# A change to a kernel

A Trainium2 kernel in raw Bass. Each change is traced through the code before it is run; then its result is given, and at the end why.

## The inputs

The reference program's inputs, by name, type and shape:

~~~text
x: float32 [4, 1024, 512]
cond_2048: float32 [4, 1024]
cond_1024: float32 [4, 512]
L0_cond_norm1_g: float32 [512]
L0_cond_norm1_b: float32 [512]
L0_cond_norm2_g: float32 [512]
L0_cond_norm2_b: float32 [512]
L0_cond_Wx: float32 [1024, 512]
L0_cond_bx: float32 [1024]
L0_cond_Wz: float32 [1024, 512]
L0_cond_bz: float32 [1024]
L0_cond_Wf: float32 [512, 1024]
L0_cond_bf: float32 [512]
L0_cond_Wada: float32 [1536, 1024]
L0_cond_bada: float32 [1536]
L0_cond_Wc1: float32 [1024, 1024]
L0_cond_bc1: float32 [1024]
L0_cond_Wc2: float32 [1024, 1024]
L0_cond_bc2: float32 [1024]
L0_cond_Wdbc1: float32 [96, 1024]
L0_cond_Wdt1: float32 [1024, 64]
L0_cond_bdt1: float32 [1024]
L0_cond_Alog1: float32 [1024, 16]
L0_cond_Dp1: float32 [1024]
L0_cond_Wdbc2: float32 [96, 1024]
L0_cond_Wdt2: float32 [1024, 64]
L0_cond_bdt2: float32 [1024]
L0_cond_Alog2: float32 [1024, 16]
L0_cond_Dp2: float32 [1024]
~~~

## The kernel

This version passes the check below. Parts that the changes do not touch are left out, as marked.

~~~python
import concourse.bass as bass
from concourse import mybir
from contextlib import ExitStack
fp32 = mybir.dt.float32
ALU = mybir.AluOpType
ACT = mybir.ActivationFunctionType
B, S, D, E, N, R = 4, 1024, 512, 1024, 16, 64
P = 128
TC = 512
NC = B * S // TC
DT = D // P
ET = E // P
KE = E // P
TB = TC // P
NG = 4
GR = N // NG
RD = R + 2 * N
# ... lines 18 to 24 stand in the diff
class Count:
    def __init__(self, b, i, per_b, per_i, c):
        self.b, self.i, self.per_b, self.per_i, self.c = b, i, per_b, per_i, c
    def __add__(self, o):
        if isinstance(o, int):
            return Count(self.b, self.i, self.per_b, self.per_i, self.c + o)
        return Count(self.b, self.i, self.per_b + o.per_b, self.per_i + o.per_i, self.c + o.c)
    def __sub__(self, o):
        return self + o * -1
    def __mul__(self, k):
        return Count(self.b, self.i, self.per_b * k, self.per_i * k, self.c * k)
    __rmul__ = __mul__
    def value(self):
        assert self.c >= 0 and self.per_b >= 0 and self.per_i >= 0
        v = self.c
        if self.per_i:
            v = self.i * self.per_i + v
        if self.per_b:
            v = self.b * self.per_b + v
        return v
def value(x):
    return x if isinstance(x, int) else x.value()
def setup_kernel(nc, t, scratch):
    with ExitStack() as ctx:
        def sb(name, shape):
            return ctx.enter_context(nc.sbuf_tensor(name, shape, fp32))
        def sem(name):
            return ctx.enter_context(nc.semaphore(name))
        gate = t["gate"]
        ident = t["ident"]
        xn2 = sb("xn2", [P, NC * TB, D])
        wada = xn2[:, 0:24, :].rearrange("p a d -> p (a d)").rearrange("p (k m) -> p k m", k=KE)
        wz = sb("wz", [P, KE, D])
        gs = sb("gs", [P, B, 2, D])
        wct = sb("wct", [P, 2, KE, P])
        wcz = sb("wcz", [P, 2, D])
        wczt = sb("wczt", [P, 2, D])
        xin = sb("xin", [P, 2, TB, D])
# ... lines 63 to 68 left out
        par = sb("par", [P, 2, ET, NP_])
# ... lines 70 to 83 left out
        c_in, wada_in, rows_in, fold_in, cols_in = (sem(n) for n in
                                                    ("c_in", "wada_in", "rows_in", "fold_in", "cols_in"))
        wct_in = [sem(f"wct_in{j}") for j in range(2)]
        id_ready, gs_out, gs_in, par_out = (sem(n) for n in ("id_ready", "gs_out", "gs_in", "par_out"))
        cc_step, silu_ready, ada_mm, row_step, par_ready = (sem(n) for n in (
            "cc_step", "silu_ready", "ada_mm", "row_step", "par_ready"))
        gate_ready, fold_mm, wcz_ready, bcz_ready, wczt_mm, wczt_ready = (sem(n) for n in (
            "gate_ready", "fold_mm", "wcz_ready", "bcz_ready", "wczt_mm", "wczt_ready"))
        proj_ready, bias_ready, bias_mm = (sem(n) for n in ("proj_ready", "bias_ready", "bias_mm"))
        wcz_out = [sem(f"wcz_out{j}") for j in range(2)]
        x_in = [sem(f"x_in{j}") for j in range(2)]
        stats_step, ve_ready, rs_ready, n0_ready, n1_ready, x1_ready, xsk_ready, n2_ready, xsk_out = (
            sem(n) for n in ("stats_step", "ve_ready", "rs_ready", "n0_ready", "n1_ready", "x1_ready",
                             "xsk_ready", "n2_ready", "xsk_out"))
        xnt_mm, xnt_ready, dbc_mm, dbo_ready = (sem(n) for n in (
            "xnt_mm", "xnt_ready", "dbc_mm", "dbo_ready"))
        xnt_out = [sem(f"xnt_out{j}") for j in range(2)]
        dbo_out = [sem(f"dbo_out{j}") for j in range(2)]
# ... lines 102 to 104 left out
        def _(sp):
            sp.dma_start(ct[:], t["cT"]).then_inc(c_in, 16)
            for n, (src, m) in enumerate((("g1", 0), ("b1", 0), ("bada", 0), ("bada", 1))):
                sp.dma_start(rows[:, n, :], t[src][m * D:(m + 1) * D].partition_broadcast(B)).then_inc(rows_in, 16)
# ... lines 109 to 111 left out
            sp.dma_start(par[:], t["par"]).then_inc(fold_in, 16)
# ... lines 113 to 115 left out
            def gain_round_trip():
                sp.wait_ge(row_step, 4)
                sp.dma_start(scratch["gs"], rows[:, 4:6, :]).then_inc(gs_out, 16)
                sp.wait_ge(gs_out, 16)
                sp.dma_start(gs[:].rearrange("p b m d -> p (b m d)"),
                             scratch["gs"].rearrange("b m d -> (b m d)").partition_broadcast(P)).then_inc(gs_in, 16)
            for f in range(NF):
# ... lines 123 to 127 left out
                if f >= 3:
                    g = f - 3
                    sp.wait_ge(wczt_ready, g + 1)
                    sp.dma_start(scratch["wz"][g], wczt[:, g % 2, :]).then_inc(wcz_out[g % 2], 16)
            for g in range(NF - 3, NF):
                sp.wait_ge(wczt_ready, g + 1)
                sp.dma_start(scratch["wz"][g], wczt[:, g % 2, :]).then_inc(wcz_out[g % 2], 16)
            sp.wait_ge(par_ready, 2)
            sp.wait_ge(bcz_ready, NF)
            sp.dma_start(scratch["par"].rearrange("f p n -> p f n"),
                         par[:].rearrange("p a e n -> p (a e) n")).then_inc(par_out, 16)
            for c in range(NC):
                for r in ([c, NC] if c == NC - 2 else [c]):
                    if r == c:
                        sp.wait_ge(xnt_ready, DT * (c + 1))
                    sp.dma_start(scratch["xn"][r], xnt[:, c % 2]).then_inc(xnt_out[c % 2], 16)
                for d in range(2):
                    sp.wait_ge(dbo_ready, 2 * c + d + 1)
                    for r in ([c, NC] if c == NC - 2 else [c]):
                        sp.dma_start(scratch["dl"][d, r], dbo[0:R, d, :]).then_inc(dbo_out[d], 16)
                        sp.dma_start(scratch["bc"][d, r], dbo[R:RD, d, :]).then_inc(dbo_out[d], 16)
# ... lines 149 to 154 left out
        def _(pool):
            nc.gpsimd.memset(mhalf[:], -0.5)
            nc.gpsimd.memset(ident[:], 0.0).then_inc(id_ready, 1)
# ... lines 158 to 164 left out
            with pool.Fori(0, NC // 2) as b:
                for k in range(2):
                    c = 2 * b + k
                    for half in range(2):
                        pool.wait_ge(ve_ready, 2 * c + half + 1)
                        nc.gpsimd.tensor_tensor(rs[:], ve[:], mhalf[:], ALU.pow).then_inc(rs_ready, 1)
                        if half == 0:
                            for j in range(TB):
                                pool.wait_ge(n1_ready, TB * c + j + 1)
                                nc.gpsimd.tensor_tensor(xin[:, k, j, :], xin[:, k, j, :], shift[:],
                                                        ALU.add).then_inc(x1_ready, 1)
# ... lines 176 to 181 left out
                    pool.dma_start(scratch["xs"][c], xsk[:]).then_inc(xsk_out, 16)
# ... lines 183 to 188 left out
        def _(act):
# ... lines 190 to 192 left out
            nc.scalar.activation(cc[:], cc[:], ACT.Exp, scale=-1.0).then_inc(cc_step, 1)
            act.wait_ge(cc_step, 2)
            nc.scalar.activation(cc[:], cc[:], ACT.Ln, bias=1.0).then_inc(cc_step, 1)
            act.wait_ge(cc_step, 3)
            nc.scalar.activation(cc[:], cc[:], ACT.Exp, scale=-1.0).then_inc(cc_step, 1)
            act.wait_ge(fold_in, 64)
            nc.scalar.activation(par[:, :, :, PA:PA + N].rearrange("p a e n -> p (a e) n"),
                                 par[:, :, :, PA:PA + N].rearrange("p a e n -> p (a e) n"),
                                 ACT.Exp).then_inc(par_ready, 1)
            for f in range(NF + 1):
                if f < NF:
# ... lines 204 to 206 left out
                    nc.scalar.activation(wcz[:, f % 2, :], ps[f % 2][:], ACT.Copy).then_inc(wcz_ready, 1)
                    act.wait_ge(bias_mm, f + 1)
                    bcz = par[:, f // ET, f % ET, PBZ:PBZ + 1]
                    nc.scalar.activation(bcz, ps[4][:, f:f + 1], ACT.Identity, bias=bcz).then_inc(bcz_ready, 1)
                if f >= 1:
# ... lines 212 to 214 left out
                    nc.scalar.activation(wczt[:, (f - 1) % 2, :], ps[2 + (f - 1) % 2][:], ACT.Copy).then_inc(wczt_ready, 1)
            act.wait_ge(cols_in, 64)
            for c in range(NC):
# ... lines 218 to 220 left out
                for d in range(DT):
                    act.wait_ge(xnt_mm, DT * c + d + 1)
                    nc.scalar.activation(xnt[:, c % 2, d, :], ps[d][:], ACT.Identity, scale=cols[:, 0, d:d + 1],
                                         bias=cols[:, 1, d:d + 1]).then_inc(xnt_ready, 1)
        @block.vector
        def _(dve):
            dve.wait_ge(c_in, 16)
            nc.vector.tensor_scalar(cc[:], ct[:], LOW, None, ALU.max).then_inc(cc_step, 1)
            dve.wait_ge(cc_step, 4)
            nc.vector.tensor_tensor(ct[:], ct[:], cc[:], ALU.mult).then_inc(silu_ready, 1)
            dve.wait_ge(par_ready, 1)
            nc.vector.tensor_scalar(par[:, :, :, PA:PA + N].rearrange("p a e n -> p (a e) n"),
                                    par[:, :, :, PA:PA + N].rearrange("p a e n -> p (a e) n"),
                                    -1.0, None, ALU.mult).then_inc(par_ready, 1)
            dve.wait_ge(ada_mm, 3)
            dve.wait_ge(rows_in, 64)
            nc.vector.scalar_tensor_tensor(out=rows[:, 3, :], in0=ps[1][0:B, :], scalar=1.0, in1=rows[:, 3, :],
                                           op0=ALU.add, op1=ALU.add).then_inc(row_step, 1)
            nc.vector.tensor_tensor(rows[:, 2, :], ps[0][0:B, :], rows[:, 2, :], ALU.add).then_inc(row_step, 1)
            dve.wait_ge(row_step, 2)
            nc.vector.tensor_tensor(rows[:, 4, :], rows[:, 0, :], rows[:, 3, :], ALU.mult)
            nc.vector.tensor_tensor(rows[:, 1, :], rows[:, 1, :], rows[:, 3, :], ALU.mult).then_inc(row_step, 1)
            dve.wait_ge(row_step, 3)
            nc.vector.tensor_tensor(rows[:, 5, :], rows[:, 1, :], rows[:, 2, :], ALU.add).then_inc(row_step, 1)
            dve.wait_ge(cols_in, 64)
            for d in range(DT):
                nc.vector.tensor_scalar(gate[:, :, d], ps[7][:, d * B:(d + 1) * B], cols[:, 2, d:d + 1], None,
                                        ALU.add).then_inc(gate_ready, 1)
            dve.wait_ge(gs_in, 16)
            def normalise(c, b, k):
                for half in range(2):
# ... lines 252 to 262 left out
                    nc.vector.tensor_scalar(ve[:], mv[:, :, 1], EPS, None, ALU.add).then_inc(ve_ready, 1)
                    dve.wait_ge(rs_ready, 2 * c + half + 1)
                    for j in range(TB):
                        if half == 0:
                            nc.vector.tensor_scalar(xin[:, k, j, :], xin[:, k, j, :], mv[:, j, 0:1], rs[:, j:j + 1],
                                                    ALU.subtract, ALU.mult).then_inc(n0_ready, 1)
                        else:
                            nc.vector.tensor_scalar(xn2[:, bass.ds(TB * c + j, 1), :], xin[:, k, j, :], mv[:, j, 0:1],
                                                    rs[:, j:j + 1], ALU.subtract, ALU.mult).then_inc(n2_ready, 1)
                    if half == 0:
                        for j in range(TB):
                            dve.wait_ge(n0_ready, TB * c + j + 1)
                            nc.vector.tensor_tensor(xin[:, k, j, :], xin[:, k, j, :], gs[:, bass.ds(b, 1), 0, :],
                                                    ALU.mult).then_inc(n1_ready, 1)
# ... lines 277 to 280 left out
            for d in range(2):
                dve.wait_ge(wczt_mm, ET * (d + 1))
                nc.vector.tensor_copy(wproj[:, d].rearrange("p a r -> p (a r)"), ps[5 + d][:, 0:DT * RD]).then_inc(proj_ready, 1)
            nc.vector.tensor_copy(dbias[:], ps[7][0:RD, 32:34]).then_inc(bias_ready, 1)
            dve.wait_ge(bias_ready, 1)
            for c in range(NC):
                for d in range(2):
# ... lines 288 to 290 left out
                    nc.vector.tensor_scalar(dbo[:, d, :], ps[4 + d][0:RD, :], dbias[:, d:d + 1], None,
                                            ALU.add).then_inc(dbo_ready, 1)
        @block.tensor
        def _(pe):
# ... lines 295 to 325 left out
            pe.wait_ge(gate_ready, DT)
# ... lines 327 to 343 left out
            for c in range(NC):
                pe.wait_ge(n2_ready, TB * (c + 1))
                for d in range(DT):
                    if c >= 1:
                        pe.wait_ge(xnt_ready, DT * (c - 1) + d + 1)
                    for j in range(TB):
                        last = nc.tensor.matmul(ps[d][:, j * P:(j + 1) * P], xn2[:, TB * c + j, d * P:(d + 1) * P],
                                                ident[:], start=True, stop=True, is_transpose=True)
                    last.then_inc(xnt_mm, 1)
                pe.wait_ge(xnt_ready, DT * (c + 1))
                pe.wait_ge(proj_ready, 2)
                for d in range(2):
                    if c >= 1:
                        pe.wait_ge(dbo_ready, 2 * (c - 1) + d + 1)
                    for k in range(DT):
                        last = nc.tensor.matmul(ps[4 + d][0:RD, :], wproj[:, d, k, :], xnt[:, c % 2, k, :],
                                                start=(k == 0), stop=(k == DT - 1))
                    last.then_inc(dbc_mm, 1)
def ssm_kernel(nc, t, scratch):
    with ExitStack() as ctx:
        def sb(name, shape):
            return ctx.enter_context(nc.sbuf_tensor(name, shape, fp32))
        def sem(name):
            return ctx.enter_context(nc.semaphore(name))
        gate, ident = t["gate"], t["ident"]
        bcb = sb("bcb", [P, 2, GR, NG, TC])
        decay = sb("decay", [P, 2, NG, TC])
        state = sb("state", [P, GR, NG, TC])
        xn = sb("xn", [P, 2, DT, TC])
# ... lines 373 to 408 stand in the diff
                    return Count(b, i, per_b, per_i if n in (1, 2) else 0, c)
                self.b, self.s = count(1, 0, 0), s
                self.first, self.last = n == 0, n == ET - 1
                self.j = n % 2
                self.backward = s >= 2
                tile = count(0, 2, n)
                pair = count(0, 1, n // 2)
# ... lines 416 to 431 stand in the diff
            with eng.Fori(0, B) as b:
                for s in range(SEGS):
                    unit(Unit(b, s, None, 0))
                    with eng.Fori(0, (ET - 2) // 2) as i:
                        unit(Unit(b, s, i, 1))
                        unit(Unit(b, s, i, 2))
# ... lines 438 to 443 stand in the diff
            def load_unit(j, tile):
                sp.dma_start(wzs[:, j, :], scratch["wz"][tile]).then_inc(unit_in[j], 16)
                sp.dma_start(wdt[:, j, :], t["wdtT"][tile]).then_inc(unit_in[j], 16)
                sp.dma_start(par[:, j, :], scratch["par"][tile]).then_inc(unit_in[j], 16)
            def load_tokens(chunk, s):
                sp.dma_start(xn[:, s % 2], scratch["xn"][chunk]).then_inc(xn_in[s % 2], 16)
                sp.dma_start(dl[:, s % 2, :], scratch["dl"][s // 2, chunk]).then_inc(xn_in[s % 2], 16)
            def load_row_group(which, chunk, s, g):
                rows = scratch["bc"][s // 2, chunk, N * which + NG * g:N * which + NG * (g + 1), :]
                sp.dma_start(bcb[:, which, g].rearrange("p n t -> p (n t)"),
                             rows.rearrange("n t -> (n t)").partition_broadcast(P)
                             ).then_inc((b_in, c_in)[which][g], 16)
            load_unit(0, 0)
            load_tokens(0, 0)
            for g in range(GR):
                for which in range(2):
# ... lines 460 to 481 stand in the diff
                if x.last:
                    for g in range(GR):
                        for which, used in ((0, dbu_ready), (1, prod_ready)):
                            sp.wait_ge(used, value(GR * x.q + g + 1))
# ... lines 486 to 499 stand in the diff
                sp.wait_ge(c_in[g], 16 * (SEGS * B + 1))
# ... lines 501 to 536 stand in the diff
                        pe.wait_ge(y_read, value(x.q + 1))
                        for k in range(TB):
                            nc.tensor.matmul(yps[x.j][:, k * P:(k + 1) * P], ud[:, x.j, k * P:(k + 1) * P], ident[:],
                                             start=(k == 0), stop=False, is_transpose=True, skip_group_check=True)
                    pe.wait_ge(prod_ready, value(GR * x.q + g + 1))
                    for n in range(NG):
                        for k in range(TB):
                            last = nc.tensor.matmul(yps[x.j][:, k * P:(k + 1) * P], state[:, g, n, k * P:(k + 1) * P],
# ... lines 545 to 564 stand in the diff
                            last = nc.tensor.matmul(ops[d][:, k * P:(k + 1) * P], xskip[:, k, d * P:(d + 1) * P],
                                                    ident[:], start=(k == 0), stop=False, is_transpose=True,
# ... lines 567 to 589 stand in the diff
                    if g == 0:
                        act.wait_ge(delta_ready, value(x.q + 1))
                    act.wait_ge(scanned, value(GR * x.q + g + 1))
                    for n in range(NG):
                        m = NG * g + n
# ... lines 595 to 633 stand in the diff
                                            du[:, x.j:x.j + 1, :].broadcast_to([P, NG, TC]),
                                            ALU.mult).then_inc(dbu_ready, 1)
            units(pool, unit)
        @block.vector
# ... lines 638 to 672 stand in the diff
                                                   in1=res[:, d, :], op0=ALU.mult, op1=ALU.add).then_inc(res_ready, 1)
# ... lines 674 to 721 stand in the diff
def build(nc, t):
    with ExitStack() as ctx:
        scratch = {
            "gs": nc.dram_tensor("gs_s", (B, 2, D), fp32).ap(),
            "wz": nc.dram_tensor("wz_s", (2 * ET, P, D), fp32).ap(),
            "par": nc.dram_tensor("par_s", (2 * ET, P, NP_), fp32).ap(),
            "xn": nc.dram_tensor("xn_s", (NC + 1, P, DT, TC), fp32).ap(),
# ... lines 729 to 735 stand in the diff
        setup_kernel(nc, t, scratch)
        ssm_kernel(nc, t, scratch)
def kernel(**inputs):
    import numpy as np
    import concourse.bacc as bacc
    from concourse.bass_utils import run_bass_kernel_spmd
    a = {k.replace("L0_cond_", ""): np.asarray(v) for k, v in inputs.items()}
    def tiles(m):
        return m.reshape(m.shape[0] // P, P, *m.shape[1:]).swapaxes(0, 1)
    x = a["x"]
    xc = x.reshape(NC, TB, P, D).transpose(0, 2, 1, 3)
    par = np.concatenate([np.concatenate([
        tiles(a[f"Alog{d}"]),
        *(tiles(a[n].reshape(E, 1)) for n in (f"bc{d}", f"bdt{d}", f"Dp{d}", "bx"))], axis=2)[:, None]
        for d in (1, 2)], axis=1)
    arrays = {
        "x": np.concatenate([xc, xc[:2]]),
        "xT": x.reshape(B, 2, TC, DT, P).transpose(0, 1, 4, 3, 2).reshape(NC, P, DT, TC),
        "cT": tiles(a["cond_2048"].T).reshape(P, KE * B),
        "wadaT": tiles(a["Wada"].T),
        "g1": a["norm1_g"], "b1": a["norm1_b"], "bada": a["bada"], "bf": a["bf"],
        "g2": a["norm2_g"].reshape(DT, P).T, "b2": a["norm2_b"].reshape(DT, P).T,
        "bgate": a["bada"][2 * D:].reshape(DT, P).T,
        "Wz": tiles(a["Wz"]), "bz": a["bz"].reshape(KE, P).T,
        "wcT": np.concatenate([a[f"Wc{d}"].reshape(ET, P, KE, P).transpose(0, 3, 2, 1) for d in (1, 2)]),
        "wdbcT": np.stack([tiles(a[f"Wdbc{d}"].T) for d in (1, 2)], axis=1),
        "wdtT": np.concatenate([a[f"Wdt{d}"].reshape(ET, P, R).transpose(0, 2, 1) for d in (1, 2)]),
        "wxT": a["Wx"].reshape(ET, P, DT, P).transpose(0, 3, 2, 1).reshape(ET, P, D),
        "wfT": a["Wf"].T.reshape(ET, P, D),
        "par": par,
# ... lines 766 to 768 left out
    for name, v in arrays.items():
        v = np.ascontiguousarray(v)
        feed[f"in_{name}"] = v
        t[name] = nc.dram_tensor(f"in_{name}", v.shape, mybir.dt.from_np(v.dtype), kind="ExternalInput").ap()
    t["out"] = nc.dram_tensor("out_t", (NC, P, DT, TC), fp32, kind="ExternalOutput").ap()
# ... lines 774 to 776 left out
~~~

## The check

Each version is built for the chip and then run in the instruction-level simulator with its race detector on. The run must end, and the outputs must be finite and agree with the reference within bounds. A version can fail by a data race, a semaphore race, a deadlock, NaN or inf, wrong values, a read of memory that it has not written, or a refusal by the build. The simulator fills memory that was never written with NaN and refuses most reads of bytes that still belong to an earlier tile.

## Change 1, to the kernel above

~~~diff
--- before.py
+++ after.py
@@ -18,7 +18,6 @@
 SEGS = 4
 HALF = [0, 1, 1, 0]
 UPB = SEGS * ET
-BIG = 30.0
 LOW = -40.0
 EPS = 1e-5
 PA, PBZ, PBD, PDP, PBX, NP_ = 0, N, N + 1, N + 2, N + 3, N + 4
@@ -373,36 +372,38 @@
         dl = sb("dl", [R, 2, TC])
         wzs = sb("wzs", [P, 2, D])
         wdt = sb("wdt", [R, 2, P])
-        wx = sb("wx", [P, 2, D])
-        wf = sb("wf", [P, 2, D])
+        wtail = sb("wtail", [P, 2, D])
         par = sb("upar", [P, 2, NP_])
         u, delta, du, ud = (sb(n, [P, 2, TC]) for n in ("u", "delta", "du", "ud"))
         soft = sb("soft", [P, TC])
-        mx, sig, act_mx = (sb(n, [P, TC]) for n in ("mx", "sig", "act_mx"))
-        ysum = sb("ysum", [P, TC])
-        yout, yfwd, ygate = (sb(n, [P, 2, TC]) for n in ("yout", "yfwd", "ygate"))
+        mx, sig = (sb(n, [P, TC]) for n in ("mx", "sig"))
+        ym = sb("ym", [P, 2, 2, TC])
+        ygate = sb("ygate", [P, 2, TC])
         xskip = sb("xskip", [P, TB, D])
         res = sb("res", [P, DT, TC])
         carry = sb("carry", [P, ET * N])
-        first_state = sb("first_state", [P, N])
+        first_state = sb("first_state", [P, 2, N])
         yps = [ctx.enter_context(nc.psum_tensor(f"yps{j}", [P, TC], fp32)) for j in range(2)]
         zps = ctx.enter_context(nc.psum_tensor("zps", [P, TC], fp32))
         dps = ctx.enter_context(nc.psum_tensor("dps", [P, TC], fp32))
         ops = [ctx.enter_context(nc.psum_tensor(f"ops{d}", [P, TC], fp32)) for d in range(DT)]
-        unit_in, tail_in, xn_in, yfwd_in, yout_out = ([sem(f"{n}{j}") for j in range(2)] for n in (
-            "unit_in", "tail_in", "xn_in", "yfwd_in", "yout_out"))
+        unit_in, tail_in, xn_in, ym_in, ym_out = ([sem(f"{n}{j}") for j in range(2)] for n in (
+            "unit_in", "tail_in", "xn_in", "ym_in", "ym_out"))
         b_in = [sem(f"b_in{g}") for g in range(GR)]
         c_in = [sem(f"c_in{g}") for g in range(GR)]
         xskip_in, res_in, res_out = sem("xskip_in"), sem("res_in"), sem("res_out")
-        z_mm, d_mm, mx_mm, group_done, tr_mm, wf_mm, init_mm = (sem(n) for n in (
-            "z_mm", "d_mm", "mx_mm", "group_done", "tr_mm", "wf_mm", "init_mm"))
-        u_ready, exp_step, soft_ready, ud_ready, decay_ready, mx_ready, sig_step, sig_ready = (sem(n) for n in (
-            "u_ready", "exp_step", "soft_ready", "ud_ready", "decay_ready", "mx_ready", "sig_step", "sig_ready"))
-        xc_ready, delta_ready, du_ready, scanned, prod_ready, y_read, clamp_ready, act_ready, y_ready, res_ready = (
-            sem(n) for n in ("xc_ready", "delta_ready", "du_ready", "scanned", "prod_ready", "y_read",
+        z_mm, d_mm, group_done, tr_mm, tail_mm, init_mm = (sem(n) for n in (
+            "z_mm", "d_mm", "group_done", "tr_mm", "tail_mm", "init_mm"))
+        u_ready, d_read, soft_step, soft_ready, ud_ready, decay_ready, mx_ready, sig_step, sig_ready = (
+            sem(n) for n in ("u_ready", "d_read", "soft_step", "soft_ready", "ud_ready", "decay_ready",
+                             "mx_ready", "sig_step", "sig_ready"))
+        delta_ready, du_ready, scanned, prod_ready, y_read, clamp_ready, act_ready, y_ready, res_ready = (
+            sem(n) for n in ("delta_ready", "du_ready", "scanned", "prod_ready", "y_read",
                              "clamp_ready", "act_ready", "y_ready", "res_ready"))
         carried, saved, dbu_ready = sem("carried"), sem("saved"), sem("dbu_ready")
         block = ctx.enter_context(nc.Block())
+        def done(count):
+            return value(count + 1)
         class Unit:
             def __init__(self, b, s, i, n):
                 def count(per_b, per_i, c):
@@ -416,16 +417,17 @@
                 self.tile = tile
                 self.q = tile + count(UPB, 0, s * ET)
                 self.qs = pair + count(UPB // 2, 0, s * (ET // 2))
+                self.f = tile + count(2 * ET, 0, s * ET)
                 self.v = tile + count(2 * ET, 0, (s - 2) * ET)
-                self.vs = pair + count(ET, 0, (s - 2) * (ET // 2))
                 self.w = count(2, 0, s - 2)
-                self.seg = count(SEGS, 0, s)
-                self.stored = pair + count(ET, 0, 0)
+                self.direction = count(2, 0, s // 2)
                 self.next_tile = count(0, 0, 0) if self.last else tile + 1
                 self.next_s = (s + 1) % SEGS if self.last else s
                 self.next_qs = self.qs + self.j
                 self.prev_s = s - 1 if self.first else s
                 self.has_prev = not (self.first and s == 0)
+                self.prev_forward = self.has_prev and self.prev_s < 2
+                self.prev_backward = self.has_prev and self.prev_s >= 2
                 self.prev_tile = count(0, 0, ET - 1) if self.first else tile - 1
                 self.prev_qs = self.qs - (1 - self.j)
         def units(eng, unit):
@@ -438,6 +440,7 @@
                     unit(Unit(b, s, None, ET - 1))
         @block.sync
         def _(sp):
+            sp.sem_inc(res_out, 16)
             def row(count):
                 v = value(count)
                 return v if isinstance(v, int) else sp.snap(v)
@@ -460,22 +463,19 @@
                     load_row_group(which, 0, 0, g)
             def unit(x):
                 next_row = row(x.next_tile + (x.next_s // 2) * ET)
-                if x.backward:
-                    tile = row(x.tile)
+                tile = row(x.tile)
                 if x.first or x.last:
                     chunk, before = row(x.b * 2 + HALF[x.s]), row(x.b * 2 + HALF[x.s - 1])
                     nxt = row(x.b * 2 + (HALF[x.s + 1] if x.s < SEGS - 1 else 2))
-                sp.wait_ge(decay_ready, value(GR * x.q))
+                sp.wait_ge(decay_ready, done(GR * x.q))
                 load_unit(1 - x.j, next_row)
-                if x.backward:
-                    if not (x.first and x.s == 2):
-                        sp.wait_ge(wf_mm, value(x.v - 1))
-                    load_tail(x.j, tile)
+                sp.wait_ge(tail_mm, done(x.q if x.first and x.s == 0 else x.q - 1))
+                sp.dma_start(wtail[:, x.j, :], t["wfT" if x.backward else "wxT"][tile]).then_inc(tail_in[x.j], 16)
                 if x.first:
                     sp.wait_ge(z_mm, value(x.q + 2))
                     load_tokens(nxt, (x.s + 1) % SEGS)
                     if x.backward:
-                        sp.wait_ge(init_mm, value(x.w))
+                        sp.wait_ge(init_mm, done(x.w))
                         sp.dma_start(xskip[:], scratch["xs"][chunk]).then_inc(xskip_in, 16)
                     if x.s == 3:
                         store_result(before, x.w)
@@ -486,14 +486,11 @@
                             load_row_group(which, nxt, (x.s + 1) % SEGS, g)
                     if x.s == 3:
                         store_result(chunk, x.w + 1)
-            def load_tail(j, tile):
-                sp.dma_start(wx[:, j, :], t["wxT"][tile]).then_inc(tail_in[j], 16)
-                sp.dma_start(wf[:, j, :], t["wfT"][tile]).then_inc(tail_in[j], 16)
             def store_result(chunk, segments):
-                sp.wait_ge(res_ready, value(DT * segments))
+                sp.wait_ge(res_ready, done(DT * segments))
                 sp.dma_start(t["out"][chunk], res[:]).then_inc(res_out, 16)
             units(sp, unit)
-            sp.wait_ge(res_out, 16 * 2 * B)
+            sp.wait_ge(res_out, 16 * (2 * B + 1))
             sp.wait_ge(xn_in[0], 32 * (2 * B + 1))
             for g in range(GR):
                 sp.wait_ge(b_in[g], 16 * (SEGS * B + 1))
@@ -501,36 +498,40 @@
         @block.tensor
         def _(pe):
             pe.sem_inc(group_done, GR)
-            def prepare_z(j, s, q, qs, b_seg):
+            for s in (tail_mm, init_mm, tr_mm):
+                pe.sem_inc(s, 1)
+            def prepare(j, s, q, qs, b_seg):
                 pe.wait_ge(unit_in[j], value(48 * (qs + 1)))
                 pe.wait_ge(xn_in[s % 2], value(32 * (b_seg + 1)))
-                pe.wait_ge(delta_ready, value(q))
+                pe.wait_ge(d_read, done(q))
                 nc.tensor.matmul(dps[:], wdt[:, j, :], dl[:, s % 2, :], start=True, stop=True).then_inc(d_mm, 1)
                 for k in range(DT):
                     last = nc.tensor.matmul(zps[:], wzs[:, j, k * P:(k + 1) * P], xn[:, s % 2, k, :],
                                             start=(k == 0), stop=(k == DT - 1))
                 last.then_inc(z_mm, 1)
-            def transpose_y(v):
-                pe.wait_ge(mx_ready, value(v + 1))
+            def transpose_y(j, q):
+                pe.wait_ge(y_read, value(q + 3))
                 for k in range(TB):
-                    last = nc.tensor.matmul(zps[:, k * P:(k + 1) * P], ysum[:, k * P:(k + 1) * P], ident[:],
+                    last = nc.tensor.matmul(zps[:, k * P:(k + 1) * P], ym[:, j, 0, k * P:(k + 1) * P], ident[:],
                                             start=True, stop=True, is_transpose=True)
                 last.then_inc(tr_mm, 1)
-            def project(j, v, stop):
-                pe.wait_ge(y_ready, value(v + 1))
+            def project(j, v, qs, stop):
+                pe.wait_ge(tail_in[j], value(16 * (qs + 1)))
+                pe.wait_ge(y_ready, done(v + 1))
                 for d in range(DT):
-                    last = nc.tensor.matmul(ops[d][:], wf[:, j, d * P:(d + 1) * P], ygate[:, j, :],
+                    last = nc.tensor.matmul(ops[d][:], wtail[:, j, d * P:(d + 1) * P], ygate[:, j, :],
                                             start=False, stop=stop, skip_group_check=True)
-                last.then_inc(wf_mm, 1)
+                last.then_inc(tail_mm, 1)
             def unit(x):
-                pe.wait_ge(u_ready, value(x.q + 1))
-                if x.backward and not (x.first and x.s == 2):
-                    pe.wait_ge(mx_ready, value(x.v))
-                    pe.wait_ge(y_ready, value(x.v - 1))
+                pe.wait_ge(u_ready, done(x.q + 1))
                 if x.first and x.s == 0:
-                    pe.wait_ge(y_ready, value(2 * ET * x.b))
+                    pe.wait_ge(y_ready, done(2 * ET * x.b))
+                elif x.prev_forward:
+                    pe.wait_ge(mx_ready, done(x.f))
+                else:
+                    pe.wait_ge(y_ready, done(x.v - 1))
                 pairs = x.b * 2 + (x.s // 2) if not x.last else x.b * 2 + ((x.s + 1) // 2)
-                prepare_z(1 - x.j, x.next_s, x.q + 1, x.next_qs, pairs)
+                prepare(1 - x.j, x.next_s, x.q + 1, x.next_qs, pairs)
                 for g in range(GR):
                     if g == 0:
                         pe.wait_ge(ud_ready, value(x.q + 1))
@@ -545,20 +546,20 @@
                                                     ident[:], start=False, stop=(g == GR - 1 and n == NG - 1),
                                                     is_transpose=True, skip_group_check=True)
                     last.then_inc(group_done, 1)
-                    if g == 0 and x.backward:
-                        pe.wait_ge(tail_in[x.j], value(32 * (x.vs + 1)))
-                        pe.wait_ge(u_ready, value(x.q + 2))
+                    if g == 0 and (x.prev_backward or not x.backward):
+                        pe.wait_ge(u_ready, done(x.q + 2))
+                    if g == 0 and x.prev_backward:
+                        transpose_y(1 - x.j, x.q - 1)
+                    if g == 0 and not x.backward:
+                        pe.wait_ge(tail_in[x.j], value(16 * (x.qs + 1)))
                         for k in range(DT):
-                            last = nc.tensor.matmul(zps[:], wx[:, x.j, k * P:(k + 1) * P], xn[:, x.s % 2, k, :],
+                            last = nc.tensor.matmul(zps[:], wtail[:, x.j, k * P:(k + 1) * P], xn[:, x.s % 2, k, :],
                                                     start=(k == 0), stop=(k == DT - 1))
-                        last.then_inc(mx_mm, 1)
-                    if g == 1 and x.prev_s >= 2 and x.has_prev:
-                        pe.wait_ge(y_read, value(x.q + 2))
-                        transpose_y(x.v)
-                    if g == 2 and x.prev_s >= 2 and x.has_prev:
-                        project(1 - x.j, x.v - 1, x.first)
+                        last.then_inc(tail_mm, 1)
+                    if g == 1 and x.prev_backward:
+                        project(1 - x.j, x.v - 1, x.prev_qs, x.first)
                 if x.first and x.backward:
-                    pe.wait_ge(res_ready, value(DT * x.w))
+                    pe.wait_ge(res_ready, done(DT * x.w))
                     pe.wait_ge(xskip_in, value(16 * (x.w + 1)))
                     for d in range(DT):
                         for k in range(TB):
@@ -567,23 +568,31 @@
                                                     skip_group_check=True)
                     last.then_inc(init_mm, 1)
                 if x.last and x.s == 3:
-                    pe.wait_ge(y_read, value(x.q + 3))
-                    transpose_y(x.v)
-                    project(x.j, x.v, True)
-            prepare_z(0, 0, 0, 0, 0)
+                    transpose_y(x.j, x.q)
+                    project(x.j, x.v, x.qs, True)
+            prepare(0, 0, 0, 0, 0)
             units(pe, unit)
         @block.scalar
         def _(act):
-            def prepare(j, q, qs):
+            nc.scalar.preload_act_table_set("natural_log_exp_and_others")
+            for s in (d_read, u_ready, decay_ready, mx_ready):
+                act.sem_inc(s, 1)
+            for j in range(2):
+                act.sem_inc(ym_out[j], 16)
+            def start_delta(j, q, qs):
                 act.wait_ge(unit_in[j], value(48 * (qs + 1)))
-                act.wait_ge(xc_ready, value(q + 1))
-                nc.scalar.activation(soft[:], soft[:], ACT.Exp).then_inc(exp_step, 1)
-                act.wait_ge(exp_step, value(q + 1))
-                nc.scalar.activation(soft[:], soft[:], ACT.Ln, bias=1.0).then_inc(soft_ready, 1)
+                act.wait_ge(d_mm, value(q + 1))
+                nc.scalar.activation(soft[:], dps[:], ACT.Abs, bias=par[:, j, PBD:PBD + 1]).then_inc(soft_step, 1)
+                nc.scalar.activation(delta[:, j, :], dps[:], ACT.Relu, bias=par[:, j, PBD:PBD + 1]).then_inc(d_read, 1)
+            def finish_soft(j, q):
+                act.wait_ge(soft_step, value(2 * q + 1))
+                nc.scalar.activation(soft[:], soft[:], ACT.Exp, scale=-1.0).then_inc(soft_step, 1)
                 act.wait_ge(z_mm, value(q + 1))
                 nc.scalar.activation(u[:, j, :], zps[:], ACT.Identity, bias=par[:, j, PBZ:PBZ + 1]).then_inc(u_ready, 1)
-                act.wait_ge(u_ready, value(q + 1))
-                act.wait_ge(group_done, value(GR * q))
+                act.wait_ge(soft_step, value(2 * q + 2))
+                nc.scalar.activation(soft[:], soft[:], ACT.Ln, bias=1.0).then_inc(soft_ready, 1)
+                act.wait_ge(u_ready, done(q + 1))
+                act.wait_ge(group_done, value(GR * q + 1))
                 nc.scalar.activation(ud[:, j, :], u[:, j, :], ACT.Copy, scale=par[:, j, PDP:PDP + 1]).then_inc(ud_ready, 1)
             def unit(x):
                 for g in range(GR):
@@ -595,39 +604,52 @@
                         last = nc.scalar.activation(decay[:, g % 2, n, :], delta[:, x.j, :], ACT.Exp,
                                                     scale=par[:, x.j, PA + m:PA + m + 1])
                     last.then_inc(decay_ready, 1)
+                    if g == 0:
+                        act.wait_ge(decay_ready, done(GR * x.q))
+                        start_delta(1 - x.j, x.q + 1, x.next_qs)
                     if g == 1:
-                        prepare(1 - x.j, x.q + 1, x.next_qs)
+                        finish_soft(1 - x.j, x.q + 1)
                         if x.backward:
-                            act.wait_ge(yout_out[x.j], value((x.stored + (ET // 2 if x.s == 2 else 0) + 1) * 16))
-                            act.wait_ge(y_read, value(x.q + 1))
-                            act.dma_start(yfwd[:, x.j, :], scratch["y"][HALF[x.s], value(x.tile)]).then_inc(yfwd_in[x.j], 16)
+                            act.wait_ge(ym_out[x.j], value(16 * (x.b * ET + ET + 1)))
+                            if not (x.first and x.s == 2):
+                                act.wait_ge(y_ready, done(x.v - 1))
+                            act.dma_start(ym[:, x.j], scratch["ym"][HALF[x.s], value(x.tile)]).then_inc(ym_in[x.j], 16)
                     if g == 1 and x.last and x.backward:
-                        act.wait_ge(res_out, value(16 * x.w))
+                        act.wait_ge(res_out, value(16 * (x.w + 1)))
                         act.dma_start(res[:], t["xT"][value(x.b * 2 + HALF[x.s])]).then_inc(res_in, 16)
-                    if g == 2 and x.backward:
-                        act.wait_ge(mx_mm, value(x.v + 1))
-                        act.wait_ge(act_ready, value(x.v))
-                        nc.scalar.activation(mx[:], zps[:], ACT.Identity, bias=par[:, x.j, PBX:PBX + 1]).then_inc(mx_ready, 1)
-                if x.has_prev and x.prev_s < 2:
+                    if g == 2 and x.prev_forward:
+                        if x.prev_s == 0:
+                            act.wait_ge(y_ready, done(2 * ET * x.b))
+                        act.wait_ge(ym_out[1 - x.j], value(16 * (x.prev_qs - x.b * ET + 1)))
+                        act.wait_ge(group_done, value(GR * (x.q + 1)))
+                        act.wait_ge(y_read, value(x.q + 1))
+                        nc.scalar.activation(ym[:, 1 - x.j, 0, :], yps[1 - x.j][:], ACT.Copy).then_inc(y_read, 1)
+                        act.wait_ge(clamp_ready, value(x.f))
+                        nc.scalar.activation(sig[:], sig[:], ACT.Exp, scale=-1.0).then_inc(sig_step, 1)
+                        act.wait_ge(sig_step, value(2 * x.f - 1))
+                        nc.scalar.activation(sig[:], sig[:], ACT.Ln, bias=1.0).then_inc(sig_step, 1)
+                        act.wait_ge(sig_step, value(2 * x.f))
+                        nc.scalar.activation(sig[:], sig[:], ACT.Exp, scale=-1.0).then_inc(sig_ready, 1)
+                if x.prev_forward:
                     act.wait_ge(y_read, value(x.q + 2))
-                    act.dma_start(scratch["y"][HALF[x.prev_s], value(x.prev_tile)],
-                                  yout[:, 1 - x.j, :]).then_inc(yout_out[1 - x.j], 16)
-                if x.backward:
-                    act.wait_ge(clamp_ready, value(x.v + 1))
-                    nc.scalar.activation(sig[:], sig[:], ACT.Exp, scale=-1.0).then_inc(sig_step, 1)
-                    act.wait_ge(sig_step, value(2 * x.v + 1))
-                    nc.scalar.activation(sig[:], sig[:], ACT.Ln, bias=1.0).then_inc(sig_step, 1)
-                    act.wait_ge(sig_step, value(2 * x.v + 2))
-                    nc.scalar.activation(sig[:], sig[:], ACT.Exp, scale=-1.0).then_inc(sig_ready, 1)
-            nc.scalar.preload_act_table_set("natural_log_exp_and_others")
-            prepare(0, 0, 0)
+                    act.wait_ge(act_ready, done(x.f))
+                    act.dma_start(scratch["ym"][HALF[x.prev_s], value(x.prev_tile)],
+                                  ym[:, 1 - x.j]).then_inc(ym_out[1 - x.j], 16)
+                if not x.backward:
+                    act.wait_ge(tail_mm, done(x.q + 1))
+                    act.wait_ge(act_ready, done(x.f))
+                    nc.scalar.activation(mx[:], zps[:], ACT.Identity, bias=par[:, x.j, PBX:PBX + 1]).then_inc(mx_ready, 1)
+            start_delta(0, 0, 0)
+            finish_soft(0, 0)
             units(act, unit)
+            for j in range(2):
+                act.wait_ge(ym_out[j], 16 * (ET * B + 1))
         @block.gpsimd
         def _(pool):
             def unit(x):
                 for g in range(GR):
                     if g == 0:
-                        pool.wait_ge(du_ready, value(x.q + 1))
+                        pool.wait_ge(du_ready, done(x.q + 1))
                     pool.wait_ge(b_in[g], value(16 * (x.b * SEGS + x.s + 1)))
                     pool.wait_ge(group_done, value(GR * x.q + g + 1))
                     nc.gpsimd.tensor_tensor(state[:, g], bcb[:, 0, g],
@@ -638,35 +660,26 @@
         def _(dve):
             dve.sem_inc(scanned, 2)
             dve.sem_inc(y_read, 2)
-            def clamp_delta(j, q, qs):
-                dve.wait_ge(unit_in[j], value(48 * (qs + 1)))
-                dve.wait_ge(d_mm, value(q + 1))
-                nc.vector.tensor_scalar(soft[:], dps[:], par[:, j, PBD:PBD + 1], BIG, ALU.add, ALU.min).then_inc(xc_ready, 1)
+            for s in (du_ready, act_ready, y_ready, res_ready, carried):
+                dve.sem_inc(s, 1)
             def finish_delta(j, q):
                 dve.wait_ge(soft_ready, value(q + 1))
-                nc.vector.scalar_tensor_tensor(out=delta[:, j, :], in0=dps[:], scalar=par[:, j, PBD:PBD + 1],
-                                               in1=soft[:], op0=ALU.add, op1=ALU.max).then_inc(delta_ready, 1)
+                nc.vector.tensor_tensor(delta[:, j, :], delta[:, j, :], soft[:], ALU.add).then_inc(delta_ready, 1)
             def finish_du(j, q):
                 dve.wait_ge(delta_ready, value(q + 1))
-                dve.wait_ge(u_ready, value(q + 1))
+                dve.wait_ge(u_ready, done(q + 1))
                 nc.vector.tensor_tensor(du[:, j, :], delta[:, j, :], u[:, j, :], ALU.mult).then_inc(du_ready, 1)
-            def read_y(j, s, q, qs, v, b):
+            def sum_y(j, q, qs, b):
                 dve.wait_ge(group_done, value(GR * (q + 2)))
-                if s < 2:
-                    dve.wait_ge(yout_out[j], value(16 * (qs - b * ET)))
-                    nc.vector.tensor_copy(yout[:, j, :], yps[j][:]).then_inc(y_read, 1)
-                else:
-                    dve.wait_ge(yfwd_in[j], value(16 * (qs - b * ET - ET + 1)))
-                    dve.wait_ge(tr_mm, value(v))
-                    nc.vector.tensor_tensor(ysum[:], yps[j][:], yfwd[:, j, :], ALU.add).then_inc(y_read, 1)
-                    dve.wait_ge(sig_ready, value(v + 1))
-                    nc.vector.tensor_tensor(act_mx[:], mx[:], sig[:], ALU.mult).then_inc(act_ready, 1)
-            def gate_y(j, v):
-                dve.wait_ge(act_ready, value(v + 1))
-                dve.wait_ge(tr_mm, value(v + 1))
-                nc.vector.tensor_tensor(ygate[:, j, :], zps[:], act_mx[:], ALU.mult).then_inc(y_ready, 1)
-            def results(b, w, v):
-                dve.wait_ge(wf_mm, value(v))
+                dve.wait_ge(ym_in[j], value(16 * (qs - b * ET - ET + 1)))
+                dve.wait_ge(y_read, value(q + 2))
+                nc.vector.tensor_tensor(ym[:, j, 0, :], yps[j][:], ym[:, j, 0, :], ALU.add).then_inc(y_read, 1)
+            def gate_y(j, v, tails):
+                dve.wait_ge(tr_mm, done(v + 1))
+                dve.wait_ge(tail_mm, done(tails))
+                nc.vector.tensor_tensor(ygate[:, j, :], zps[:], ym[:, j, 1, :], ALU.mult).then_inc(y_ready, 1)
+            def results(b, w, tails):
+                dve.wait_ge(tail_mm, done(tails))
                 dve.wait_ge(res_in, value(16 * (w + 1)))
                 for d in range(DT):
                     nc.vector.scalar_tensor_tensor(out=res[:, d, :], in0=ops[d][:], scalar=gate[:, bass.ds(value(b), 1), d],
@@ -674,48 +687,71 @@
             def unit(x):
                 step = -1 if x.backward else 1
                 second = x.s % 2 == 1
-                odd = x.b * (2 * ET) + x.tile + (x.s // 2) * ET
-                if second:
-                    nc.vector.tensor_copy(first_state[:], carry[:, bass.ds(value(x.tile * N), N)]).then_inc(carried, 1)
-                    dve.wait_ge(carried, value(odd + 1))
-                for g in range(GR):
-                    dve.wait_ge(decay_ready, value(GR * x.q + g + 1))
-                    dve.wait_ge(dbu_ready, value(GR * x.q + g + 1))
-                    for n in range(NG):
-                        m = NG * g + n
-                        h = state[:, g, n, ::step]
-                        last = nc.vector.tensor_tensor_scan(h, decay[:, g % 2, n, ::step], h,
-                                                            first_state[:, m:m + 1] if second else 0.0,
-                                                            ALU.mult, ALU.add)
-                    last.then_inc(scanned, 1)
-                    if g == 0:
-                        clamp_delta(1 - x.j, x.q + 1, x.next_qs)
-                    if g == 1:
-                        finish_delta(1 - x.j, x.q + 1)
-                    if g == 1 and x.has_prev:
-                        read_y(1 - x.j, x.prev_s, x.q - 1, x.prev_qs, x.v - 1 if x.prev_s >= 2 else None, x.b)
-                    if g == 1:
-                        finish_du(1 - x.j, x.q + 1)
-                    if g == 2 and x.backward:
-                        dve.wait_ge(mx_ready, value(x.v + 1))
-                        nc.vector.tensor_scalar(sig[:], mx[:], LOW, None, ALU.max).then_inc(clamp_ready, 1)
+                firsts = x.direction * ET + x.tile
+                def scan(g, n):
+                    m = NG * g + n
+                    h = state[:, g, n, ::step]
+                    return nc.vector.tensor_tensor_scan(h, decay[:, g % 2, n, ::step], h,
+                                                        first_state[:, x.j, m:m + 1] if second else 0.0,
+                                                        ALU.mult, ALU.add)
+                def save_carry(g):
+                    edge = 0 if x.backward else TC - 1
+                    dve.wait_ge(scanned, value(GR * x.q + g + 3))
+                    if x.first and g == 0:
+                        dve.wait_ge(carried, done(ET * x.direction))
+                    nc.vector.tensor_copy(carry[:, bass.ds(value(x.tile * N + NG * g), NG)],
+                                          state[:, g, :, edge]).then_inc(saved, 1)
+                def product(g):
+                    dve.wait_ge(c_in[g], value(16 * (x.b * SEGS + x.s + 1)))
                     dve.wait_ge(scanned, value(GR * x.q + g + 3))
                     if not second:
-                        edge = 0 if x.backward else TC - 1
-                        nc.vector.tensor_copy(carry[:, bass.ds(value(x.tile * N + NG * g), NG)],
-                                              state[:, g, :, edge]).then_inc(saved, 1)
-                        dve.wait_ge(saved, value(odd * GR + g + 1))
-                    dve.wait_ge(c_in[g], value(16 * (x.b * SEGS + x.s + 1)))
+                        dve.wait_ge(saved, value(firsts * GR + g + 1))
                     nc.vector.tensor_tensor(state[:, g], state[:, g], bcb[:, 1, g], ALU.mult).then_inc(prod_ready, 1)
-                    if g == 2 and x.has_prev and x.prev_s >= 2:
-                        gate_y(1 - x.j, x.v - 1)
+                if second:
+                    dve.wait_ge(carried, done(firsts + 1))
+                for g in range(GR):
+                    dve.wait_ge(decay_ready, done(GR * x.q + g + 1))
+                    dve.wait_ge(dbu_ready, value(GR * x.q + g + 1))
+                    scan(g, 0)
+                    if g > 0 and not second:
+                        save_carry(g - 1)
+                    for n in range(1, NG):
+                        last = scan(g, n)
+                    last.then_inc(scanned, 1)
+                    if g == 0 and x.prev_forward:
+                        dve.wait_ge(mx_ready, done(x.f))
+                        dve.wait_ge(act_ready, done(x.f - 1))
+                        nc.vector.tensor_scalar(sig[:], mx[:], LOW, None, ALU.max).then_inc(clamp_ready, 1)
+                    if g == 1 and x.prev_backward:
+                        sum_y(1 - x.j, x.q - 1, x.prev_qs, x.b)
+                    if g == 2:
+                        finish_delta(1 - x.j, x.q + 1)
+                        if x.prev_backward:
+                            gate_y(1 - x.j, x.v - 1, x.q - 2)
+                        finish_du(1 - x.j, x.q + 1)
+                    if g == 3 and x.prev_forward:
+                        if x.prev_s == 0:
+                            dve.wait_ge(y_ready, done(2 * ET * x.b))
+                        dve.wait_ge(ym_out[1 - x.j], value(16 * (x.prev_qs - x.b * ET + 1)))
+                        dve.wait_ge(sig_ready, value(x.f))
+                        nc.vector.tensor_tensor(ym[:, 1 - x.j, 1, :], mx[:], sig[:], ALU.mult).then_inc(act_ready, 1)
+                    if g > 0:
+                        product(g - 1)
+                if x.next_s % 2 == 1:
+                    later = x.b * 2 + x.next_s // 2
+                    dve.wait_ge(saved, value((later * ET + x.next_tile + 1) * GR))
+                    dve.wait_ge(scanned, value(GR * x.q + 2))
+                    nc.vector.tensor_copy(first_state[:, 1 - x.j, :],
+                                          carry[:, bass.ds(value(x.next_tile * N), N)]).then_inc(carried, 1)
+                if not second:
+                    save_carry(GR - 1)
+                product(GR - 1)
                 if x.first and x.s == 3:
-                    results(x.b, x.w - 1, x.v)
+                    results(x.b, x.w - 1, x.q)
                 if x.last and x.s == 3:
-                    read_y(x.j, x.s, x.q, x.qs, x.v, x.b)
-                    gate_y(x.j, x.v)
-                    results(x.b, x.w, x.v + 1)
-            clamp_delta(0, 0, 0)
+                    sum_y(x.j, x.q, x.qs, x.b)
+                    gate_y(x.j, x.v, x.q - 1)
+                    results(x.b, x.w, x.q + 1)
             finish_delta(0, 0)
             finish_du(0, 0)
             units(dve, unit)
@@ -729,7 +765,7 @@
             "dl": nc.dram_tensor("dl_s", (2, NC + 1, R, TC), fp32).ap(),
             "bc": nc.dram_tensor("bc_s", (2, NC + 1, 2 * N, TC), fp32).ap(),
             "xs": nc.dram_tensor("xs_s", (NC, P, TB, D), fp32).ap(),
-            "y": nc.dram_tensor("y_s", (2, ET, P, TC), fp32).ap(),
+            "ym": nc.dram_tensor("ym_s", (2, ET, P, 2, TC), fp32).ap(),
         }
         t["gate"] = ctx.enter_context(nc.sbuf_tensor("gate", [P, B, DT], fp32))
         t["ident"] = ctx.enter_context(nc.sbuf_tensor("ident", [P, P], fp32))
~~~

### Trace

1. The diff, hunk by hunk.
 - Constants: `BIG` goes.
 - Buffers: `wx`+`wf` become `wtail`; `act_mx`, `ysum`, `yout`, `yfwd` go; `ym [P,2,2,TC]` arrives; `first_state` gains two slots. Semaphores are renamed; `done(count)` is `value(count+1)`, paired with initial increments of 1.
 - `Unit`: `f`, `direction`, `prev_forward` and `prev_backward` arrive; `vs`, `seg`, `stored` go.
 - sync: one `wtail` load per unit, `res_out` offset by 16.
 - tensor: x-projection moves to forward units; transpose of `ym` and the `wtail` projection come one unit late.
 - scalar: softplus becomes Relu + Ln(1+Exp(-Abs)); `sig` work moves to the unit after; `ym` DMAs out and in.
 - gpsimd: `done` on `du_ready`.
 - vector: scans with a delayed product, carry and first-state prefetch.
 - DRAM `ym_s` replaces `y_s`.

2. Initial increments. tensor: `group_done` 4, `tail_mm`, `init_mm`, `tr_mm` 1. scalar: `d_read`, `u_ready`, `decay_ready`, `mx_ready` 1, `ym_out` 16 each. vector: `scanned` 2, `y_read` 2, and `du_ready`, `act_ready`, `y_ready`, `res_ready`, `carried` 1. sync: `res_out` 16. Does each plain wait match its offset? `delta_ready`, `ud_ready`, `soft_ready`, `clamp_ready`, `sig_ready`, `sig_step`, `soft_step`, `saved`, `dbu_ready` and `prod_ready` have no offset and are waited with `value`. `z_mm`, `d_mm` likewise. These agree.

3. `res_out` and `ym_out` are incremented by an engine, then by DMA. The sync increment of 16 runs before the DMA stores on the same queue; `ym_out` is raised by the scalar queue that also issues the stores. A wait for 16 on `ym_out[j]` is met by the initial increment, and no store on that slot is issued before scalar reaches it, so nothing mixes. For `res_out`, the scalar wait is `16*(w+1)`: w=0 gives 16. Could a store's partial increments meet it before the initial one? The store follows in queue order and also needs `res_ready`, which needs `res_in`, which follows that wait. Closed.

4. Delta for unit q+1. `start_delta(1-j)` at g=0 writes `soft` and `delta[1-j]`. Readers of old `delta[1-j]` (unit q-1): decay exps, covered by `decay_ready >= done(GR*q)`; the DVE `du` multiply for q-1 came long before `delta_ready` of q. That multiply (`finish_du(q-1)`) precedes `delta_ready(q)` in DVE order; scalar waits `delta_ready >= q+1` at g=0, so DVE issued `finish_du(q-1)` a unit earlier. Is its completion seen? The `dbu_ready` chain needs `du_ready`, and `scanned` follows. Closed. Old `soft` (q) was read by `finish_delta(q)`, whose `delta_ready` is q+1. Closed. `soft_step` values: 2q+1 after Abs, 2q+2 after Exp; exact.

5. PSUM `dps`: `prepare` of q waits `d_read >= q+1`. `d_read` counts Relu; the Abs is earlier on the same strict FIFO queue, reading the same bank. Completion order of Abs against the next matmul: the next `d_mm` also waits `u_ready >= done(q)`, which lies after `soft_step` of Abs was awaited. For q=1 the unit(0) wait `u_ready>=2` covers `finish_soft(0)`. Closed.

6. `zps`, forward unit q. PE: `u_ready >= done(q+1)`, then `mx_ready >= done(f)` (f=q in b=0), then z of q+1. After group 0, `u_ready >= done(q+2)`, x projection into `zps`, `tail_mm` to q+2; scalar waits `done(q+1)=q+2`, reads into `mx`, `mx_ready` becomes f+2. The next unit waits `done(f+1)=f+2`. Closed. First forward unit s=0: PE waits `y_ready >= done(2*ET*b)`; f = 16b. For b=1, y_ready total is 1+16. Good. s=1 first: prev_forward, f=8, `done(8)`. s=2 first: prev_forward, f=16, `mx_ready>=17`, 16 units gave 17. Good. v=0 there is `value(-1)` only in the else branch, not reached. In backward s=2 tile 1: `done(v-1)=done(0)=1`. Good.

7. Backward `zps`: PE at unit v (prev_backward) after g=0: `u_ready >= done(q+2)`, `transpose_y(1-j, q-1)` waits `y_read >= q+2`, `tr_mm` goes to v+1. `gate_y(1-j, v-1, q-2)` waits `tr_mm >= done(v)=v+1`. Good. The next unit's z waits `y_ready >= done(v)` at v+1 (done(x.v-1)). Good. Prev_backward across b: first, s=0 has x.has_prev False, so the tail is flushed at last, s=3: `transpose_y(j,q)` waits `y_read >= q+3`, `sum_y(j,q)` increments it. At that unit's g=0 `zps` holds z of q+1, read by scalar: `u_ready >= done(q+2)` is met there (prev_backward). Good.

8. `y_read` count: starts 2; one per unit. `sum_y(q-1)` in unit q waits `y_read >= q+1` and makes q+2; forward scalar waits q+1, makes q+2. PE at unit q g=0 waits `y_read >= q+1`: `yps[j]` used by q-2, whose read brought it to q+1. Good. In s=0 first for b>=1, unit q's prev flushed already: `y_read`=q+2, waited only as >=.
 The engines alternate: s=2 first is prev_forward, so scalar copies then vector's next waits q+2. Ordered.

9. `tail_mm` counts. It is 1 plus one per tail. Forward unit q: x projection makes q+2. Backward s=2 first: no tail at unit 16, since prev is forward; then unit 17 projects v=0, making 18. So after unit q backward the count is q+1. `gate_y` at unit q waits `done(q-2)=q-1`: projection of q-3? `ygate[1-j]` for v-1 was last read by project v-3 = unit q-3, leaving the count q-3+2=q-1. Good. At unit 17: `done(15)=16`, met. Sync for `wtail[j]` at q waits `done(q-1)=q`, i.e. tail of q-2 done (q-2+2). Good. First s=0: `done(q)=q+1`, all tails of the batch through q-1. Good. `results` done(q) at s=3 first: q+1, after project of v-1 with stop. Good. Last: `done(q+1)`=q+2. Good. Sync order: does `tail_mm>=q` block z? Tail q-2 in backward is issued during unit q-1, needing nothing from sync at q. Closed.

10. `tail_in[j]` counts 16 per unit in slot: 16*(qs+1). `project(1-j, v-1, prev_qs)`. qs for q: q//2. Good. Can the load q+2 merge with waits? It is gated on tail q. Closed.

11. `ym` slots. Scalar in unit q writes `ym[1-j,0]` after `ym_out[1-j] >= 16*(prev_qs - b*ET + 1)`. Each batch stores 2*ET/2=8 per slot; qs advances 16 per batch, so prev_qs-16b... with ET=8, qs per batch UPB//2=16, and b*ET=8: qs-8b = 8b+local. Good: first wait 16, later 16 per store. Store wait: `y_read >= q+2` and `act_ready >= done(f)`. `act_ready` at unit f gives f+1. Good. 

12. Backward load: `ym_out[j] >= 16*(b*ET+ET+1)`: stores in slot j through batch b are 8b+8. Unit s=2 first (j=0) issues at g==1; the last forward unit (s=1, tile 7, slot 1) is stored at the end of unit 16, and slot-0 stores are before. Loaded tile 0: source stored by slot 0 for either half. For j=1 unit 17, the store from unit 16 precedes. Good. HALF: s=2 uses 1, s=1 uses 1. Good. Slot clobber: load at unit q into `ym[j]`, previous user q-2; `y_ready >= done(v-1)=v` means gate v-2 done. Unit 17: done(0). `ym[1]` previous: stored, `ym_out` covers. But PE transposes of it precede the gate. Good.
 Forward after backward: s=0 unit 1 waits `y_ready >= done(2*ET*b)`. Later forward units at prev_s=1 are covered by `ym_out`. Good.

13. `sig`/`mx`. DVE at unit q g=0: `mx_ready >= done(f)=f+1`, `act_ready >= done(f-1)=f`. Scalar at g=2 waits `clamp_ready >= f`: f-th clamp. Steps 2f-1, 2f. DVE product at g=3 `sig_ready>=f`. Scalar writes mx for q at the end after `act_ready >= done(f)`. Unit 0: `act_ready>=1`, initial. For first s=0 b=1: f=16, not prev_forward; `act_ready>=17`. Good. Deadlock: scalar's g=2 wait on `group_done >= GR*(q+1)` is 4 initial +4q, prior unit's groups done. DVE's last product of q-1 is at its unit end; good. But scalar at g=1 waits `finish_soft` `group_done >= GR*q+1`: group 0 of q-1... `ud[1-j]` read by q-1 group 0: 4+4(q-1)+1 = 4q+1; with q+1 passed, GR*(q+1)+1 = initial 4 + 4q + 1, unit q group 0! `ud[1-j]` is of q-1, fully read. So it awaits PE unit q group 0, needing `prod_ready` 4q+1, issued by DVE at g=1 after scanning group 1, which needs decay group 1, issued by scalar at g=1 before `finish_soft`. PE group 0 also needs `u_ready` q+1 and prior z of q+1, already. No cycle. PE after group 0 waits `u_ready>=done(q+2)`, issued earlier in `finish_soft` than that wait. Good.

14. DVE at g=2: `finish_delta` needs `soft_ready`; scalar supplies it before the `ud` wait. DVE scan g=2 needs decay 2, after `ud`, after PE group 0, after product(0), at DVE g=1. Good. At g=1, backward `sum_y(q-1)` precedes product(0): needs `group_done >= 4(q+1)`, and `ym_in` issued in unit q-1. Good. `gate_y` at g=2 precedes product(1), needs `tr_mm` from PE after group 0. Good. Scalar g=2 clamps precede. Sync's `decay_ready >= done(GR*q)`: `decay_ready` is 1+units of q. `wdt`, `par[1-j]` of q-1 also had PE readers, covered by scalar's chain, but does any scalar reader of `par[1-j]` finish later? The mx bias PBX of unit q-1 is read at the end of scalar's unit q-1, after its last decay, and sync's wait counts only decays.

15. That is the question: may `load_unit(1-j)` at sync unit q overwrite `par[1-j]` while scalar's `mx` ACTIVATE of q-1 still reads `par[:, x.j, PBX:PBX+1]`? The wait set before `load_unit` is `done(GR*q)`: `decay_ready` reaches 4q+1 at the last decay of unit q-1. `last.then_inc(decay_ready, 1)` for g=3 comes before `nc.scalar.activation(mx[:], zps[:], ACT.Identity, bias=par[:, x.j, PBX:PBX + 1])`. Between them scalar waits `tail_mm` and `act_ready >= done(f)`, which depends on DVE's g=3 product. Sync's other waits come after `load_unit`, and earlier ones of unit q-1 (`tail_mm >= done(q-2)`) do not cover it.

16. Middle trip: q=3, sync releases at `decay_ready`>=13, group 3 of unit 2. The DMA then writes `par[:,0,:]` with tile 4 while scalar may still hold the `mx` read of unit 2. Nothing orders the two; PBX is among the bytes of `par` loaded. In the prior version `mx` was taken at g==2, before the g=3 decay, so the same sync wait covered it. Here the read moved behind the increment.

17. Weighing. The remaining places close: `first_state` prefetch follows `saved` and its slot's last scan by `scanned >= GR*q+2`, and `product` runs after `save_carry` through `saved`. The `par` overwrite stands on every forward unit with a load after it. The forecast is a data race between the `par` DMA write and the scalar bias read, reported before any value comparison; wrong bias values would be the secondary result.

Verdict before the run: it fails with a data race (chance of passing: 8 in 100).

### Result

The version failed with a data race.

~~~text
RaceCondition: Single-core race (core 0)
WRITE(upar) without proper synchronization with prior op READ(upar) which is Activation instruction #114, but this WRITE is only synchronized with Activation instructions through #113. The current op is SDMA packets on HWDGE queue of SP (qSPDynamicHW) engines 0,1,2,3,4,5,6,7,8,9,10,11,12,13,14,15 (#114 on engine 0).
Prior Instruction I-4485 : ACT Activation wait:S[act_ready]>=R[Activation_tmp_4482] out=[dt.float32@mx_set:[[512, 128], [1, 512]]] in=[dt.float32@zps_set:[[512, 128], [1, 512]], dt.float32@upar_set+19:[[40, 128], [1, 1]], 1, 0] func=ActivationFunctionType.Identity  update:S[mx_ready]++1
Current Instruction I-1738 :  SP DMACopy out=[dt.float32@upar_set:[[40, 128], [1, 20]], R64[SP_bcreg0_lo:SP_bcreg0_hi]] in=[dt.float32@par_s_set:R[SP_tmp_1736][[20, 128], [1, 20]], R64[SP_bcreg0_lo:SP_bcreg0_hi]] queue=qSPDynamicHW mode=Copy oob_is_err=True cce_op=AluOpType.bypass single_packet=False ant_dge_precooked=True  update:S[unit_in0]+=16
~~~

## Trying a fix

Steps 15 and 16 found it: the WRITE(upar) is `load_unit`'s `par` DMA on SP, the prior READ(upar) the `mx` ACTIVATE, Activation #114, while the wait reaches #113. A repair needs SP to wait for that read's `mx_ready` increment whenever the previous unit is forward.

~~~diff
--- before.py
+++ after.py
@@ -469,4 +469,6 @@
                     nxt = row(x.b * 2 + (HALF[x.s + 1] if x.s < SEGS - 1 else 2))
                 sp.wait_ge(decay_ready, done(GR * x.q))
+                if x.prev_forward:
+                    sp.wait_ge(mx_ready, done(x.f))
                 load_unit(1 - x.j, next_row)
                 sp.wait_ge(tail_mm, done(x.q if x.first and x.s == 0 else x.q - 1))
~~~

`mx_ready` starts at 1 and reaches `x.f + 1` with the previous forward unit's read, so the wait is exact, also in the first backward unit. PE already waits for that count before it uses the new load, and the read needs only loads SP issued a unit earlier, so no cycle appears. Later increments come from the same queue. The remaining risk is another race that the first one hid. Chance of passing: 82 in 100.

The patched version passed the check.

The run confirms that the added wait removes the reported race and hides no second one in the simulator; the patched version was not run on a chip. It cures the fault but orders more than needed: the `wzs` and `wdt` loads now also wait for `mx_ready`, which gives up their overlap with the `mx` read. The narrower place is just before the `par` DMA. The forecast's "a unit earlier" fits `wtail`; that read's `par` load is older.

## Why change 1 failed

A DMA may overwrite SBUF bytes only after waits or drains that order it behind every earlier read of them by a compute instruction. That rule comes from the message and the code.

Before the change `mx` was taken in backward units at `g == 2`, ahead of the g=3 decays on the same queue, so the `decay_ready` wait covered it.

A chip would be exposed too: the Trainium skill, in "Trainium Architecture — The Big Picture", calls unsynchronised concurrent access to the same memory a real hazard.

The trace in hindsight. Step 15 decided it, and step 16's numbers hold.

Three phrases are false. Step 14 says "`decay_ready` is 1+units of q"; four increments come per unit, so after unit q-1 it is 1+4q, the value step 15 uses. Step 14 also gives `par[1-j]` PE readers; in `ssm_kernel` the tensor engine reads `wdt` and `wzs`, and only ScalarE reads `par`. Step 6 says the else branch would hold `value(-1)` at v=0; `done(x.v - 1)` adds 1, so it would be 0, and that branch is not reached there in any case.

The result confirms the doubt raised at the end of step 14, for slot 0. The simulator stopped at this race, so the failing run tests the closures in steps 3 to 13 at most up to that point. The patched version passes with the lines they rest on unchanged, which supports them in the simulator only.

To carry over. When a change moves a read of a DMA-refilled buffer later on its engine's queue, recheck whether the count that the refill waits for is still reached only at or after that read, or whether another wait orders the refill behind it; a count of earlier instructions on the same engine does not cover it.
